# A change to a kernel

A Trainium2 kernel in raw Bass. Each change is traced through the code before it is run; then its result is given, and at the end why.

## The inputs

From the reference program:

~~~python
kernel_name = 'mk_gnn_ffn_d1_gnn_r32_88c1e4'
~~~

The reference program's inputs, by name, type and shape:

~~~text
x: float32 [3125, 256]
src: int32 [53125]
dst: int32 [53125]
L0_gnn_weight: float32 [256, 256]
L0_gnn_bias: float32 [256]
L0_ffn_U_i: float32 [256, 256]
L0_ffn_V_i: float32 [256, 256]
L0_ffn_b_i: float32 [256]
L0_ffn_U_f: float32 [256, 256]
L0_ffn_V_f: float32 [256, 256]
L0_ffn_b_f: float32 [256]
L0_ffn_U_c: float32 [256, 256]
L0_ffn_V_c: float32 [256, 256]
L0_ffn_b_c: float32 [256]
L0_ffn_U_o: float32 [256, 256]
L0_ffn_V_o: float32 [256, 256]
L0_ffn_b_o: float32 [256]
~~~

## The kernel

This version passes the check below. Parts that the changes do not touch are left out, as marked.

~~~python
from contextlib import ExitStack
import concourse.bass as bass
from concourse import mybir
F32 = mybir.dt.float32
I32 = mybir.dt.int32
U32 = mybir.dt.uint32
F16 = mybir.dt.float16
ALU = mybir.AluOpType
ACT = mybir.ActivationFunctionType
AX_X = mybir.AxisListType.X
P = 128
EPS = 1e-5
NODE_BLOCK = 125
RUN = 5
WINDOWS = 125
HOT_WINDOWS = 4
# ... lines 17 to 23 stand in the diff
def kernel_body(nc, x, src, dst, dst_src, w_gnn, b_gnn, U_i, V_i, b_i, U_c, V_c, b_c, U_o, V_o, b_o, out):
    N, D = x.shape
    E = src.shape[0]
    H = U_i.shape[1]
    DH = D // P
    HH = H // P
    CHUNKS = N // STEPS
    NB = NODE_BLOCK
    BLOCKS = N // NB
    GROUPS_S = STEPS // RUN
    EDGE_ROWS = 125
    EDGE_COLS = E // EDGE_ROWS
    ROW_PARTS = 5
    ROW_LEN = EDGE_COLS // ROW_PARTS
    WIN_EDGES = P
    NW = GROUPS_S * WINDOWS
    WIN_BATCHES = GROUPS_S
    WIN_ROWS = CHUNKS
    KEYS = RUN * BLOCKS
    GROUPS = -(-NW // HOT_WINDOWS)
    KEYS_WIDE = GROUPS * HOT_WINDOWS
    LINE = 2 * D + 2
    MT = 3 * HH
    G_RUN = 8
    X_CHUNK = 5
    COLS = [(0, (CHUNKS + 1) // 2), ((CHUNKS + 1) // 2, CHUNKS)]
    assert N == CHUNKS * STEPS == BLOCKS * NB and CHUNKS == NB <= P and STEPS == RUN * GROUPS_S
    assert D == DH * P and H == HH * P and D == H and BLOCKS == STEPS and WINDOWS == CHUNKS
    assert EDGE_COLS % 2 == 1 and NW == WIN_BATCHES * WIN_ROWS and 4 * KEYS <= 512 and KEYS <= P
    assert E == EDGE_ROWS * ROW_PARTS * ROW_LEN and BLOCKS % X_CHUNK == 0
    h_dram = nc.dram_tensor("h_dram", (N, LINE), F16, kind="Internal").ap()
    x1_dram = nc.dram_tensor("x1_dram", (N, D), F32, kind="Internal").ap()
    ORDER_S = [(FIRST_GROUP + g) % GROUPS_S for g in range(GROUPS_S)]
    ORDER = [RUN * s + r for s in ORDER_S for r in range(RUN)]
    with ExitStack() as ctx:
        def sb(name, shape, dt=F32):
            return ctx.enter_context(nc.sbuf_tensor(name, shape, dt))
        def ps(name, shape, dt=F32):
            return ctx.enter_context(nc.psum_tensor(name, shape, dt))
        def sem(name):
            return ctx.enter_context(nc.semaphore(name))
        x_sb = sb("x_sb", [NB, BLOCKS, D])
        COUNTS_AT = 3 * RUN * MT * CHUNKS
        COUNTS_LEN = RUN * BLOCKS * P // 2
        gx_flat = sb("gx", [P, COUNTS_AT + COUNTS_LEN])
        gx = gx_flat[:, 0:STEPS * MT * CHUNKS].rearrange("p (s m k) -> p s m k", s=STEPS, m=MT)
        at = [0]
        def early(parts, n, dt=F32):
            a = gx_flat[0:parts, at[0]:at[0] + n]
            at[0] += n
            return a if dt == F32 else a.bitcast(dt)
        z = early(NB, 4 * D).rearrange("p (b d) -> p b d", b=4)
        zT = early(P, 3 * DH * NB, F16).rearrange("p (b c d n) -> p b c d n", b=3, c=2, d=DH)
        w_sb = early(P, DH * D + D)
        dst_rows = early(EDGE_ROWS, EDGE_COLS, I32)
        assert at[0] <= RUN * MT * CHUNKS
        at[0] = RUN * MT * CHUNKS
        U_sb = early(P, DH * 3 * H).rearrange("p (d n h) -> p d n h", d=DH, n=3)
        V_sb = early(P, HH * 3 * H).rearrange("p (d n h) -> p d n h", d=HH, n=3)
        inside = early(P, KEYS_WIDE)
        low_key = early(P, KEYS_WIDE)
        assert at[0] <= COUNTS_AT
# ... lines 86 to 89 left out
        before = early(EDGE_ROWS, -(-ROW_PARTS * NW // 2), F16)[:, 0:ROW_PARTS * NW].rearrange("p (q w) -> p q w", q=ROW_PARTS)
# ... lines 91 to 111 left out
        h_start = sb("h_start", [P, HH, CHUNKS])
        C_START = RUN
        c_st = sb("c_st", [P, RUN + 1, HH, CHUNKS])
# ... lines 115 to 155 left out
        h16 = sb("h16", [P, 2, HH, CHUNKS], F16)
# ... lines 157 to 169 left out
        gate = sb("gate", [P, 2, MT, n_half])
# ... lines 171 to 175 left out
        gate_w, ig_w, hc_w, tc_w = whole(gate, MT), whole(ig, HH), whole(hc, HH), whole(tc, HH)
# ... lines 177 to 190 left out
        EDGES_FIRST = 4
        def edges_at(a, b):
            to, at_col = (bank[2 + a], b) if b < EDGES_FIRST else (bank[7], a)
            return to[:, at_col * WIN_ROWS:(at_col + 1) * WIN_ROWS]
# ... lines 195 to 245 left out
        line_stored = sem("line_stored")
# ... lines 247 to 261 left out
        e_ps = sem("e_ps")
        e_gate = sem("e_gate")
        e_hc = sem("e_hc")
# ... lines 265 to 268 left out
        e_h = sem("e_h")
        e_lo = sem("e_lo")
# ... lines 271 to 305 left out
        POST = DONE - HIDDEN
# ... lines 307 to 310 left out
        def c_before(t):
            return C_START if slot_of(t) == 0 else slot_of(t) % RUN
# ... lines 313 to 316 left out
        def h_before(t):
            return h_start[:, :, :] if slot_of(t) == 0 else h_after(t - 1)
        def h_after(t):
            if ends_round(t):
                return h_start[:, :, :]
            return h_states[:, slot_of(t), :, :]
# ... lines 323 to 336 left out
        assert FULL == HIDDEN
# ... lines 338 to 351 left out
        UNITS = MT // 2
# ... lines 353 to 365 left out
        E_SEED, E_PRODUCTS, E_GATE, E_OUT, E_OUT_GATE, E_TANH, E_CELL, E_STATE = 1, 5, 6, 11, 12, 15, 16, 25
        E_LOW = 26
        LAST_PARTS = {E_SEED: 0, E_PRODUCTS: 1, E_GATE: 2, E_CELL: 3, E_OUT: 4, E_OUT_GATE: 5, E_TANH: 6, E_STATE: 8,
                      E_LOW: 10}
        LAST_TURNS = {21: 609, 22: 620, 23: 631}
        FULL_PARTS = {E_SEED: 637, E_PRODUCTS: 638, E_LOW: 640, E_GATE: 641, E_CELL: 642, E_OUT: 643, E_OUT_GATE: 644,
                      E_TANH: 644, E_STATE: 646}
        def early_turn(w, part):
            for t in range(1, HIDDEN + 1):
                if t == FULL:
                    at = FULL_PARTS[part]
                else:
                    at = LAST_TURNS[t] + LAST_PARTS[part] if t in LAST_TURNS else (t + 3) * BLOCKS + 5 + part
                if w == at:
                    return t
            return 0
# ... lines 382 to 413 left out
        def _(sp):
# ... lines 415 to 428 left out
            sp.dma_start(h_dram.rearrange("(j p) f -> p j f", p=NB), line).then_inc(line_stored, 16)
# ... lines 430 to 443 left out
            def general_blocks():
# ... lines 445 to 451 left out
                sp.wait_ge(gx_ready, MT * (len(BATCHES) + BLOCKS))
# ... lines 453 to 461 left out
        def _(pool):
# ... lines 463 to 467 left out
                           base=RUN * FIRST_GROUP, channel_multiplier=0,
                           allow_small_or_imprecise_dtypes=True).then_inc(iotas, 1)
            nc.gpsimd.iota(row_thr[:, n_later * CHUNKS:NW], pattern=[[RUN, GROUPS_S - n_later], [STEPS, CHUNKS]],
                           base=0, channel_multiplier=0, allow_small_or_imprecise_dtypes=True).then_inc(iotas, 1)
            nc.gpsimd.iota(col_thr[:, 0:n_later], pattern=[[RUN, n_later]], base=RUN * FIRST_GROUP,
                           channel_multiplier=STEPS, allow_small_or_imprecise_dtypes=True).then_inc(iotas, 1)
            nc.gpsimd.iota(col_thr[:, n_later:GROUPS_S], pattern=[[RUN, GROUPS_S - n_later]], base=0,
                           channel_multiplier=STEPS, allow_small_or_imprecise_dtypes=True).then_inc(iotas, 1)
            nc.gpsimd.memset(ones[:, :], 1.0).then_inc(consts, 1)
            nc.gpsimd.memset(ident[:, :], 0.0).then_inc(ident_zero, 1)
            pool.wait_ge(ident_zero, 1)
            nc.gpsimd.affine_select(out=ident[:, :], in_=ident[:, :], compare_op=ALU.not_equal, fill=1.0, base=0,
                                    pattern=[[-1, P]], channel_multiplier=1).then_inc(consts, 1)
            nc.gpsimd.iota(iota[:, :, :], pattern=[[1, P], [0, 2]], base=0, channel_multiplier=0,
                           allow_small_or_imprecise_dtypes=True).then_inc(consts, 1)
            nc.gpsimd.memset(ones16[:, :], 1.0).then_inc(consts, 1)
            nc.gpsimd.memset(ones_col[:, :], 1.0).then_inc(consts, 1)
            nc.gpsimd.memset(ones_row[:, :], 1.0).then_inc(consts, 1)
            nc.gpsimd.memset(kp[:, GROUPS - 1, :, HOT_WINDOWS - kp_last:HOT_WINDOWS], -1.0).then_inc(consts, 1)
            nc.gpsimd.memset(counts[0][:, :, :, NB:P], 0.0).then_inc(consts, 1)
            nc.gpsimd.memset(line[:, :, 2 * D:LINE], 1.0).then_inc(consts, 1)
            pool.wait_ge(rows_known, 1)
            for b in range(WIN_BATCHES):
                pool.indirect_dma_start(
                    win_rows[:, b, :], None, dst.rearrange("(r c) -> r c", c=ROW_LEN),
                    bass.IndirectOffsetOnAxis(ap=row_i[:, b:b + 1].bitcast(U32), axis=0),
                ).then_inc(win_rows_in[b], 16)
            pool.wait_ge(starts_known, 1)
            for b in range(WIN_BATCHES):
                pool.indirect_dma_start(
                    win_edges[:, b, :, :].rearrange("p e a -> p (e a)"), None, dst_src,
                    bass.IndirectOffsetOnAxis(ap=start_i[:, b:b + 1].bitcast(U32), axis=0),
                ).then_inc(win_edges_in[b], 16)
            for in_ in win_edges_in:
                pool.wait_ge(in_, 16)
            nc.gpsimd.tensor_copy(win_edges_f, win_edges.rearrange("p b e a -> p a b e")).then_inc(edges_f, 1)
            weights_seq = [0]
            def halve(w, by):
                nc.gpsimd.tensor_scalar(w, w, by, None, ALU.mult).then_inc(halved, 1)
                weights_seq[0] += 1
            pool.wait_ge(weights_in, 16 * 9)
            for n in (0, 2):
                halve(U_sb[:, :, n, :], 0.5)
                halve(gb[:, n, :], 0.5)
                halve(V_sb[:, :, n, :], 0.25)
            halve(V_sb[:, :, 1, :], 0.5)
            nc.gpsimd.memset(c_st[:, :, :, :], 0.0).then_inc(e_start, 1)
            nc.gpsimd.memset(h16[:, 0, :, :], 0.0).then_inc(e_start, 1)
            roots = [0]
            def root(turn, j):
                y, t, v = rstd[:, j:j + 1], newton[:, j:j + 1], var_eps[:, j:j + 1]
                def link(ins):
                    roots[0] += 1
                    ins.then_inc(root_seq, 1)
                    pool.wait_ge(root_seq, roots[0])
                pool.wait_ge(guess_ready, turn + 1)
                for three in (3.0, 12.0):
                    link(nc.gpsimd.tensor_scalar(t, y, v, y, ALU.mult, ALU.mult))
                    link(nc.gpsimd.tensor_scalar(y, t, -three, y, ALU.add, ALU.mult))
                link(nc.gpsimd.tensor_scalar(t, y, v, y, ALU.mult, ALU.mult))
                link(nc.gpsimd.tensor_scalar(t, t, -0.5 / 4096.0, 1.5 / 16.0, ALU.mult, ALU.add))
                nc.gpsimd.tensor_tensor(y, y, t, ALU.mult).then_inc(root_ready, 1)
# ... lines 530 to 540 stand in the diff
                    early_old_part(j - 2)
                elif 1 <= j - 3 <= HIDDEN and j != BLOCKS + 1:
                    early_old_part(j - 3)
                if j - 1 < BLOCKS - 1:
                    root(j - 1, ORDER[j - 1])
            def low_part(q, h, seen):
                c0, c1 = COLS[q]
                pool.wait_ge(h_ready[q], seen)
                pool.wait_ge(hi_ready[q], seen)
                nc.gpsimd.tensor_tensor(h16[:, 1, :, c0:c1], h[:, :, c0:c1], h16[:, 0, :, c0:c1],
                                        ALU.subtract).then_inc(lo_ready[q], 1)
            def old_part(q, h, c):
# ... lines 553 to 559 stand in the diff
                    if n - 1 + q > 0:
                        pool.wait_ge(c_ready[1 - q], n - 1 + q)
                    if n > 1:
                        pool.wait_ge(h_ready[q], n - 1)
                    old_part(q, h_before(t), c_before(t))
            def general_block(j):
                if j == 0:
                    pool.wait_ge(line_stored, 16)
                    pool.wait_ge(g_rows_ready, 1)
                def one(e, b):
                    turn = e + j * EDGE_COLS
                    if not isinstance(e, int) or turn >= 2:
                        pool.wait_ge(g_used, turn - (0 if isinstance(e, int) and e == 0 else 1))
                        pool.sem_inc(waits_passed)
                    nc.gpsimd.tensor_copy(g_src_now[:, b:b + 1], g_src[:, bass.ds(e, 1)]).then_inc(g_src_copied, 1)
                    pool.wait_ge(g_src_copied, turn + 1)
                    pool.sem_inc(waits_passed)
                    pool.indirect_dma_start(
                        g_rows[:, b, :], None, h_dram,
                        bass.IndirectOffsetOnAxis(ap=g_src_now[:, b:b + 1].bitcast(U32), axis=0),
                    ).then_inc(g_rows_in[j // G_RUN][b], 16)
                tiles_of(pool, one)
                root(BLOCKS + j, j)
            def general_blocks():
                for j in range(BLOCKS):
                    general_block(j)
            def run_round(done, starts):
                pool.wait_ge(start_ready, starts)
                pool.sem_inc(waits_passed)
                def step(seen, before, after, c):
                    old_part(0, before, c)
                    low_part(1, before, seen)
                    old_part(1, before, c)
                    low_part(0, after, seen + 1)
                low_part(0, h_start[:, :, :], done + starts)
                for r in range(RUN):
                    step(done + (starts + r), h_states[:, r - 1, :, :] if r else h_start[:, :, :],
                         h_states[:, r, :, :], r if r else C_START)
                with pool.Fori(1, GROUPS_S) as s:
                    for r in range(RUN):
                        step(s * RUN + (done + (starts + r)), h_step(s * RUN + (r - 1)), h_step(s * RUN + r), r)
            where_far(pool, general_blocks, run_round, None)
        @block.scalar
        def _(act):
            act.dma_start(w_sb[:, 0:DH * D].rearrange("p (d h) -> p d h", d=DH),
                          w_gnn.rearrange("(a p) h -> p a h", p=P)).then_inc(w_in, 16)
            with nc.allow_non_contiguous_dma("bias to every partition"):
                act.dma_start(w_sb[:, DH * D:(DH + 1) * D], b_gnn.partition_broadcast(P)).then_inc(w_in, 16)
            x_steps = x.rearrange("(c t) d -> c t d", t=STEPS)
            for c in range(1, BLOCKS // X_CHUNK, 2):
                js = slice(c * X_CHUNK, (c + 1) * X_CHUNK)
                act.dma_start(x_sb[:, js, :], x_steps[:, js, :]).then_inc(x_in[c], 16)
            sqrts = [0]
            def deviation(j0, j1):
                sqrts[0] += 1
                act.wait_ge(var_ready, sqrts[0])
                nc.scalar.activation(sd[:, j0:j1], var_eps[:, j0:j1], ACT.Sqrt).then_inc(sqrt_ready, 1)
            def first_norm(j):
                act.wait_ge(rstd_ready, j // X_CHUNK + 1)
                if j >= 4:
                    act.wait_ge(zT_ps, j - 3)
                nc.scalar.activation(z[:, j % 4, :], x_sb[:, j, :], ACT.Identity, bias=shift[:, j:j + 1],
# ... lines 622 to 641 left out
                if i == HOT_WINDOWS - 1 and g >= 2:
                    act.wait_ge(sum_ps, RUN * (g - 1))
                n0, n = i - last, last + 1
                nc.scalar.activation(counts[g % 2][:, :, :, n0:n0 + n],
                                     ps_count[group % 3][0:NB, 0:n * KEYS].rearrange(
                                         "p (n r t) -> p r t n", n=n, r=RUN),
                                     ACT.Copy).then_inc(counted, 1)
            deviation(0, X_CHUNK)
            for c in range(BLOCKS // X_CHUNK):
                for j in range(c * X_CHUNK, (c + 1) * X_CHUNK + (2 if (c + 1) * X_CHUNK == BLOCKS else 0)):
                    if j == 0:
                        act.wait_ge(scales_ready, 1)
                        nc.scalar.activation(W16[:, 0, :, :],
                                             w_sb[:, 0:DH * D].rearrange("p (d h) -> p d h", d=DH), ACT.Copy,
                                             scale=w_scale[:, 0:1]).then_inc(w_hi, 1)
                    if j == 0:
                        first_norm(0)
                    if j % X_CHUNK == 2 and (c + 2) * X_CHUNK <= BLOCKS:
                        deviation((c + 1) * X_CHUNK, (c + 2) * X_CHUNK)
                    if j + 1 < BLOCKS:
                        first_norm(j + 1)
                    if j < BLOCKS:
                        act.wait_ge(zT_ps, j + 1)
                        if j >= 3:
                            act.wait_ge(line_ps, j - 2)
                        nc.scalar.activation(zT[:, j % 3, 0, :, :],
                                             bank[5 + j % 2][:, 0:DH * NB].rearrange("p (d n) -> p d n", d=DH),
                                             ACT.Copy).then_inc(zT_hi, 1)
                    if j >= 2:
                        act.wait_ge(line_ps, j - 1)
                        nc.scalar.activation(line[:, j - 2, D:2 * D], bank[(j - 2) % 2][0:NB, 0:D], ACT.Copy
                                             ).then_inc(line_hi, 1)
                    if j == TURN_KEYS:
                        copy_keys()
                    for k in first_hots(j - 1):
                        counts_out(HOT_WINDOWS * k + HOT_WINDOWS - 1)
            tile = 0
            def gates_out(at, n):
                nonlocal tile
                if tile == 0:
                    act.wait_ge(gx_scales_ready, 2)
                act.wait_ge(gx_ps, tile // 2 + 1)
                for half in range(2):
                    m = tile % MT
                    nc.scalar.activation(
                        gx[:, at:at + n, m, :],
                        gates_bank(tile // 2)[:, half * TB * NB:half * TB * NB + n * NB].rearrange(
                            "p (s k) -> p s k", s=n),
                        ACT.Identity, bias=gb[:, m // HH, m % HH:m % HH + 1],
                        scale=gx_scale[:, 0:1]).then_inc(gx_ready, 1)
                    tile += 1
            def early_seed(t, m0, m1):
                if m0 == 0:
                    if t == 1:
                        act.wait_ge(bits_early, 1)
                    else:
                        act.wait_ge(e_gate, 2 * (t - 1))
                    act.wait_ge(gx_ready, MT * (batch_of(at_gx(t))[0] + 1))
                else:
                    act.wait_ge(e_gate, 2 * t - 1)
                nc.scalar.activation(ps_early[:, 0:(m1 - m0) * CHUNKS].rearrange("p (m k) -> p m k", k=CHUNKS),
                                     gx[:, at_gx(t), m0:m1, :], ACT.Copy).then_inc(e_seed, 1)
            def early_gate(t, m0, m1):
                act.wait_ge(e_ps, 2 * t - (1 if m0 == 0 else 0))
                nc.scalar.activation(gate_w[:, m0:m1, :],
                                     ps_early[:, 0:(m1 - m0) * CHUNKS].rearrange("p (m k) -> p m k", k=CHUNKS),
                                     ACT.Tanh, scale=w_unscale[:, 2:3]).then_inc(e_gate, 1)
            def early_tanh(t):
                of, to = early_cols(t)
                act.wait_ge(e_c, t)
                nc.scalar.activation(tc_w[:, :, of], c_st[:, c_after(t), :, to], ACT.Tanh, scale=0.5).then_inc(e_tc, 1)
            for k in range(first_hots(BLOCKS + 1).start, OUTS):
                counts_out(min(HOT_WINDOWS * (k + 1), WINDOWS) - 1)
            UV_HIGH = (56, 62, 68, 74, 80, 86)
            for w in range(PLACES_END):
                if w + WINDOWS < NW:
                    counts_out(w + WINDOWS)
                if w in UV_HIGH:
                    if w == UV_HIGH[0]:
                        act.wait_ge(scales_ready, 2)
                    n, u, w_from, w16 = uv_parts[UV_HIGH.index(w)]
                    nc.scalar.activation(w16[:, 0, :, n * H:(n + 1) * H], w_from[:, :, n, :], ACT.Copy,
                                         scale=w_scale[:, 1 + u:2 + u]).then_inc(uv_hi, 1)
                t = early_turn(w, E_SEED)
                if t:
                    early_seed(t, 0, 2 * HH)
                t = early_turn(w, E_GATE)
                if t:
                    early_gate(t, 0, 2 * HH)
                    early_seed(t, 2 * HH, MT)
                t = early_turn(w, E_OUT_GATE)
                if t:
                    early_gate(t, 2 * HH, MT)
                t = early_turn(w, E_TANH)
                if t:
                    early_tanh(t)
                for _, (j0, j1), u in gates_at(w, out=True):
                    gates_out(j0, j1 - j0)
                t = block_at(w, HIGH_AT)
                if t is not None:
                    act.wait_ge(z2T_ps, t + 1)
                    batch, at_b = batch_of(t)
                    if batch >= 2 and at_b == 0:
                        act.wait_ge(gx_ps, UNITS * (batch - 1))
                    nc.scalar.activation(z2T[:, batch % 2, 0, :, at_b, :],
                                         ps_zT[:, 0:DH * NB].rearrange("p (d n) -> p d n", d=DH),
                                         ACT.Copy).then_inc(z2T_hi, 1)
            assert tile == MT * len(BATCHES)
            def seed_ig(q, s):
                c0, c1 = COLS[q]
                n = c1 - c0
                nc.scalar.activation(ps_g[q][:, 0:2 * HH * n].rearrange("p (m k) -> p m k", k=n),
                                     gx[:, bass.ds(s, 1), 0:2 * HH, c0:c1], ACT.Copy).then_inc(ig_seed[q], 1)
            def seed_o(q, s):
                c0, c1 = COLS[q]
                n = c1 - c0
                nc.scalar.activation(ps_x[q][:, 0:HH * n].rearrange("p (m k) -> p m k", k=n),
                                     gx[:, bass.ds(s, 1), 2 * HH:MT, c0:c1], ACT.Copy).then_inc(o_seed[q], 1)
            def gate_ig(q, turn):
                c0, c1 = COLS[q]
                n = c1 - c0
                act.wait_ge(ig_ps[q], turn)
                nc.scalar.activation(gate[:, q, 0:2 * HH, 0:n],
                                     ps_g[q][:, 0:2 * HH * n].rearrange("p (m k) -> p m k", k=n), ACT.Tanh,
                                     scale=w_unscale[:, 2:3]).then_inc(ig_gate[q], 1)
            def gate_o(q, turn):
                c0, c1 = COLS[q]
                n = c1 - c0
                act.wait_ge(o_ps[q], turn)
                nc.scalar.activation(gate[:, q, 2 * HH:MT, 0:n],
                                     ps_x[q][:, 0:HH * n].rearrange("p (m k) -> p m k", k=n), ACT.Tanh,
                                     scale=w_unscale[:, 2:3]).then_inc(o_gate[q], 1)
            def cell_tanh(q, turn, c, c0, c1):
                act.wait_ge(c_ready[q], turn)
                nc.scalar.activation(tc[:, q, :, 0:c1 - c0], c_st[:, c, :, c0:c1], ACT.Tanh,
                                     scale=0.5).then_inc(tc_ready[q], 1)
            act.wait_ge(bits_set, 1)
            act.wait_ge(gx_ready, MT * len(BATCHES))
            for q in range(2):
                seed_ig(q, at_gx(HIDDEN + 1))
                seed_o(q, at_gx(HIDDEN + 1))
            for t in range(HIDDEN + 1, DONE + 1):
                n = t - HIDDEN
# ... lines 785 to 805 left out
            def general_blocks():
                for j in range(BLOCKS):
                    general_block(j)
                act.wait_ge(gx_ready, MT * (len(BATCHES) + BLOCKS))
# ... lines 810 to 842 left out
        def _(pe):
# ... lines 844 to 850 left out
            def turn_tops(n0, n1, to, times):
                pe.wait_ge(w_max_ready, times)
                for n in range(n0, n1):
                    mm = nc.tensor.transpose(to[0:1, (n - n0) * P:(n - n0 + 1) * P], w_max[:, n:n + 1], ident[:, :])
                mm.then_inc(w_max_turned, 1)
            def spread_tops(n0, n1, to, times):
                pe.wait_ge(w_max_one, times)
                nc.tensor.matmul(to[:, 2 * P:2 * P + n1 - n0], ones_row[:, :], w_one[:, n0:n1], start=True, stop=True
# ... lines 859 to 879 left out
            def keep_busy(n, to):
                for _ in range(n):
                    nc.tensor.matmul(to[:, 0:2 * P], iota[:, :, 0], iota[:, :, :].rearrange("p n g -> p (n g)"),
# ... lines 883 to 930 left out
            def gates_x(n_blocks, buf, turned):
# ... lines 932 to 941 left out
                for half in range(2):
                    m = tile % MT
# ... lines 944 to 950 left out
            def early_products(t, m0, m1):
                pe.wait_ge(e_seed, 2 * t - (1 if m0 == 0 else 0))
                if m0 == 0:
# ... lines 954 to 957 left out
                whole_ig = t == FULL and m0 == 0
                parts = PRODUCTS[:1] if t < SHARP else PRODUCTS[:2] if t < FULL or whole_ig else PRODUCTS
                for v_part, h_part in parts:
                    mm = early_product(m0, m1, v_part, h_part)
                if not whole_ig:
                    mm.then_inc(e_ps, 1)
            def early_product(m0, m1, v_part, h_part):
                for m in range(m0, m1):
                    for d in range(HH):
                        mm = nc.tensor.matmul(ps_early[:, (m - m0) * CHUNKS:(m - m0 + 1) * CHUNKS],
                                              V16[:, v_part, d, m * P:(m + 1) * P], h16[:, h_part, d, :], start=False,
                                              stop=(d == HH - 1), skip_group_check=True)
                return mm
            def early_low():
                pe.wait_ge(e_lo, 1)
                early_product(0, 2 * HH, *PRODUCTS[2]).then_inc(e_ps, 1)
            def set_bits():
                for q, (c0, c1) in enumerate(COLS):
                    for to, m in ((ps_g[q], 2 * HH), (ps_x[q], HH)):
                        mm = nc.tensor.matmul(to[:, 0:m * (c1 - c0)], V16[:, 0, 0, 0:P],
                                              V16[:, 0, 0, 0:m * (c1 - c0)], start=True, stop=True)
                mm.then_inc(bits_set, 1)
            for w in range(PLACES_END):
# ... lines 981 to 990 left out
                t = early_turn(w, E_PRODUCTS)
                if t:
                    early_products(t, 0, 2 * HH)
                if w == FULL_PARTS[E_LOW]:
                    early_low()
                t = early_turn(w, E_OUT)
                if t:
                    early_products(t, 2 * HH, MT)
# ... lines 999 to 1021 left out
            def multiply(q, m0, m1, to, part, last):
# ... lines 1023 to 1025 left out
                for m in range(m0, m1):
                    for d in range(HH):
                        mm = nc.tensor.matmul(
                            to[:, (m - m0) * n:(m - m0 + 1) * n], V16[:, v_part, d, m * P:(m + 1) * P],
                            h16[:, h_part, d, c0:c1], start=False,
                            stop=(last and d == HH - 1), skip_group_check=True)
                return mm
            def full_products(q, turn, hi_seen, lo_seen):
                pe.wait_ge(ig_seed[q], turn)
                if isinstance(hi_seen, int) and hi_seen == 0:
                    pe.wait_ge(e_hi, HIDDEN)
# ... lines 1037 to 1041 left out
                for part in PRODUCTS[:2]:
                    multiply(q, 2 * HH, MT, ps_x[q], part, False)
                if isinstance(hi_seen, int) and hi_seen == 0:
                    pe.wait_ge(e_lo, 2)
# ... lines 1046 to 1048 left out
                multiply(q, 2 * HH, MT, ps_x[q], PRODUCTS[2], True).then_inc(o_ps[q], 1)
# ... lines 1050 to 1059 left out
            for t in range(HIDDEN + 1, DONE + 1):
                n = t - HIDDEN
                for q in range(2):
                    full_products(q, n, n - 1, n)
                    for step, d in out_parts(t, q):
                        turn_out(step, d, LAST_ROUND + step + 1 - HIDDEN)
            pe.wait_ge(near_ready, 1)
            nc.tensor.matmul(ps_one[0:1, 0:1], near[:, :], ones[:, 0:1], start=True, stop=True).then_inc(near_ps, 1)
            def general_block(j):
# ... lines 1069 to 1092 left out
                pe.wait_ge(gx_ready, MT * (len(BATCHES) + j + 1))
# ... lines 1094 to 1111 left out
        def _(dve):
# ... lines 1113 to 1125 left out
            def rounded(t):
                link(nc.vector.tensor_scalar(t, t, ROUND, None, ALU.add))
                link(nc.vector.tensor_scalar(t, t, ROUND, None, ALU.subtract))
            def floor_of(to, t, n):
                link(nc.vector.tensor_scalar(to, t, 1.0 / n, -(n - 1) / (2.0 * n), ALU.mult, ALU.add))
                rounded(to)
# ... lines 1132 to 1144 left out
            link(nc.vector.tensor_scalar(row_f, bank[7][0:WIN_ROWS, 0:WIN_BATCHES], 1.0, 0.0, ALU.subtract, ALU.max))
# ... lines 1146 to 1194 left out
            def split_bias():
# ... lines 1196 to 1198 left out
                link(nc.vector.tensor_tensor(b_parts[:, 1, :], b_scaled[:, :], b_parts[:, 0, :], ALU.subtract))
# ... lines 1200 to 1215 left out
            def edge_places(k):
# ... lines 1217 to 1220 left out
                elif k == 1:
                    link(nc.vector.tensor_scalar(edge_chunk, edge_chunk, ROUND, None, ALU.add))
                    nc.vector.tensor_scalar(edge_chunk, edge_chunk, ROUND, None, ALU.subtract).then_inc(edges_placed, 1)
                elif k == 2:
                    link(nc.vector.tensor_tensor(edge_key, win_edges_f[:, 0, :, :],
                                                 col_thr.unsqueeze(2).to_broadcast([WIN_ROWS, WIN_BATCHES, WIN_EDGES]),
                                                 ALU.subtract))
# ... lines 1228 to 1252 left out
            nc.vector.scalar_tensor_tensor(out=W16[:, 1, :, :],
                                           in0=w_sb[:, 0:DH * D].rearrange("p (d h) -> p d h", d=DH),
                                           scalar=w_scale[:, 0:1], in1=W16[:, 0, :, :], op0=ALU.mult,
                                           op1=ALU.subtract).then_inc(w_split, 1)
            split_bias()
            def zT_low(t):
                dve.wait_ge(zT_hi, t + 1)
                nc.vector.tensor_tensor(zT[:, t % 3, 1, :, :],
                                        bank[5 + t % 2][:, 0:DH * NB].rearrange("p (d n) -> p d n", d=DH),
                                        zT[:, t % 3, 0, :, :], ALU.subtract).then_inc(zT_ready, 1)
# ... lines 1263 to 1268 left out
            for j in range(BLOCKS + 4):
# ... lines 1270 to 1277 left out
                if j >= 4:
                    t = j - 4
                    dve.wait_ge(line_hi, t + 1)
                    nc.vector.tensor_tensor(line[:, t, 0:D], bank[t % 2][0:NB, 0:D], line[:, t, D:2 * D],
                                            ALU.subtract).then_inc(line_ready, 1)
# ... lines 1283 to 1310 left out
            def last_root(j):
                y, t, v = rstd[:, j:j + 1], newton[:, j:j + 1], var_eps[:, j:j + 1]
                dve.wait_ge(guess_ready, BLOCKS)
                for three in (3.0, 12.0):
                    link(nc.vector.tensor_scalar(t, y, v, y, ALU.mult, ALU.mult))
                    link(nc.vector.tensor_scalar(y, t, -three, y, ALU.add, ALU.mult))
                link(nc.vector.tensor_scalar(t, y, v, y, ALU.mult, ALU.mult))
                link(nc.vector.tensor_scalar(t, t, -0.5 / 4096.0, 1.5 / 16.0, ALU.mult, ALU.add))
                dve.wait_ge(root_ready, BLOCKS - 1)
                nc.vector.tensor_tensor(y, y, t, ALU.mult).then_inc(root_ready, 1)
            def second_norm(j, turn):
                if turn == BLOCKS - 1:
                    last_root(j)
                dve.wait_ge(root_ready, turn + 1)
                if turn >= 2:
                    dve.wait_ge(z2T_ps, turn - 1)
                nc.vector.tensor_scalar(z2[:, turn % 2, :], x_sb[:, j, :], mv[:, j, 0:1], rstd[:, j:j + 1],
                                        ALU.subtract, ALU.mult).then_inc(z2_ready, 1)
            def second_low(turn, buf, pos):
                dve.wait_ge(z2T_hi, turn + 1)
                nc.vector.tensor_tensor(z2T[:, buf, 1, :, pos, :],
                                        ps_zT[:, 0:DH * NB].rearrange("p (d n) -> p d n", d=DH),
                                        z2T[:, buf, 0, :, pos, :], ALU.subtract).then_inc(z2T_ready, 1)
            def count_covered():
                def key_test(to, value, op):
                    link(nc.vector.tensor_scalar(to.rearrange("p (k g) -> p k g", g=HOT_WINDOWS), kp[:, :, KEY, :],
                                                 value, None, op))
                key_test(inside, 0.0, ALU.is_ge)
                key_test(low_key, float(KEYS), ALU.is_lt)
                link(nc.vector.tensor_tensor(inside, inside, low_key, ALU.mult))
                nc.vector.tensor_reduce(covered[:, :], inside, AX_X, ALU.add).then_inc(covered_ready, 1)
            def uv_extreme(n, w):
                if n == 1:
                    dve.wait_ge(halved, 7)
                extreme(n, w[:, :, :, :].rearrange("p d n h -> p (d n h)"))
            weights_work = {2: lambda: uv_extreme(1, U_sb),
                            14: lambda: uv_extreme(2, V_sb),
                            15: lambda: largest(1, 3),
                            32: lambda: top(1, 3, ps_zT, 2),
                            50: lambda: scales(1, 3, 13, ps_zT, 2),
                            52: lambda: x_scales(),
                            145: count_covered}
            def early_cell(t):
                dve.wait_ge(e_gate, 2 * t - 1)
                nc.vector.scalar_tensor_tensor(out=ig_w, in0=gate_w[:, 0:HH, :], scalar=1.0,
                                               in1=gate_w[:, HH:2 * HH, :], op0=ALU.add, op1=ALU.mult
                                               ).then_inc(e_ig, 1)
                dve.wait_ge(e_hc, t)
                dve.wait_ge(e_ig, t)
                of, to = early_cols(t)
                nc.vector.scalar_tensor_tensor(out=c_st[:, c_after(t), :, to], in0=hc_w[:, :, of], scalar=0.5,
                                               in1=ig_w[:, :, of], op0=ALU.mult, op1=ALU.add).then_inc(e_c, 1)
            def early_state(t):
                dve.wait_ge(e_tc, t)
                of, to = early_cols(t)
                state = nc.vector.scalar_tensor_tensor(out=h16[:, 0, :, to], in0=gate_w[:, 2 * HH:MT, of], scalar=1.0,
                                                       in1=tc_w[:, :, of], op0=ALU.add, op1=ALU.mult)
                if not ends_round(t):
                    state.then_inc(e_hi, 1)
                    return
                state.then_inc(e_start, 1)
# ... lines 1372 to 1385 stand in the diff
                if (w + WINDOWS) % HOT_WINDOWS == 0 and k < GROUPS:
                    one_hots(k)
                if w in weights_work:
                    weights_work[w]()
                b = block_at(w, FINISH_AT)
                if b is not None:
                    finish(ORDER[b], b)
                b = block_at(w, NORM_AT)
                if b is not None:
                    second_norm(ORDER[b], b)
                b = block_at(w, LOW_AT)
                if b is not None:
                    batch, at_b = batch_of(b)
                    second_low(b, batch % 2, at_b)
                if w in UV_LOW:
                    n = UV_LOW[w]
                    m, u, w_from, w16 = uv_parts[n]
                    dve.wait_ge(uv_hi, n + 1)
                    nc.vector.scalar_tensor_tensor(out=w16[:, 1, :, m * H:(m + 1) * H], in0=w_from[:, :, m, :],
                                                   scalar=w_scale[:, 1 + u:2 + u],
                                                   in1=w16[:, 0, :, m * H:(m + 1) * H], op0=ALU.mult,
                                                   op1=ALU.subtract).then_inc(uv_split, 1)
                t = early_turn(w, E_CELL)
                if t:
                    early_cell(t)
# ... lines 1411 to 1418 stand in the diff
                dve.wait_ge(ig_gate[q], turn)
                nc.vector.scalar_tensor_tensor(out=ig[:, q, :, 0:n], in0=gate[:, q, 0:HH, 0:n], scalar=1.0,
                                               in1=gate[:, q, HH:2 * HH, 0:n], op0=ALU.add, op1=ALU.mult
                                               ).then_inc(ig_ready[q], 1)
            def cell(q, turn, c, c0, c1):
                dve.wait_ge(ig_ready[q], turn)
                nc.vector.scalar_tensor_tensor(out=c_st[:, c, :, c0:c1], in0=hc[:, q, :, 0:c1 - c0], scalar=0.5,
                                               in1=ig[:, q, :, 0:c1 - c0], op0=ALU.mult, op1=ALU.add
                                               ).then_inc(c_ready[q], 1)
            def state(q, to, n):
                return nc.vector.scalar_tensor_tensor(out=to, in0=gate[:, q, 2 * HH:MT, 0:n], scalar=1.0,
                                                      in1=tc[:, q, :, 0:n], op0=ALU.add, op1=ALU.mult)
            def state_next(q, t):
                c0, c1 = cols_after(t, q)
                n = c1 - c0
                h = h_after(t)
                dve.wait_ge(tc_ready[q], t - HIDDEN)
                if not ends_round(t):
                    state(q, h16[:, 0, :, c0:c1], n).then_inc(hi_ready[q], 1)
                    state(q, h[:, :, c0:c1], n).then_inc(h_ready[q], 1)
                    return
                dve.wait_ge(o_ps[q], t - HIDDEN)
                if q == 0:
                    counted_edge(nc.vector.memset(h16[:, 0, :, 0:1], 0.0))
                    counted_edge(state(0, h[:, :, c0:c1], n))
                    counted_edge(state(0, h16[:, 0, :, c0:c1 - 1], n - 1))
                else:
                    counted_edge(state(1, h16[:, 0, :, c0:c1], n))
                    counted_edge(nc.vector.tensor_copy(h16[:, 0, :, c0 - 1:c0], h[:, :, c0 - 1:c0]))
                dve.wait_ge(edge_set, edges_set[0])
                nc.vector.sem_inc(hi_ready[q], 1)
                if q == 0:
                    nc.vector.sem_inc(h_ready[0], 1)
                else:
                    state(1, h[:, :, c0:c1], n).then_inc(h_ready[1], 1)
            def state_low(q, t):
                c0, c1 = COLS[q]
                dve.wait_ge(h_ready[q], t - HIDDEN)
                dve.wait_ge(hi_ready[q], t - HIDDEN)
                nc.vector.tensor_tensor(h16[:, 1, :, c0:c1], h_after(t)[:, :, c0:c1], h16[:, 0, :, c0:c1],
                                        ALU.subtract).then_inc(lo_ready[q], 1)
            edges_set = [0]
            def counted_edge(ins):
                ins.then_inc(edge_set, 1)
                edges_set[0] += 1
            outs = [0]
            def add_out(step, d):
                n = outs[0]
                outs[0] += 1
                dve.wait_ge(hT_ready, n + 1)
                cols = slice(d * P, (d + 1) * P)
                nc.vector.scalar_tensor_tensor(out=x_sb[:, step, cols], in0=ps_out[n % len(ps_out)][0:CHUNKS, 0:P],
                                               scalar=0.5, in1=x_sb[:, step, cols], op0=ALU.mult, op1=ALU.add
                                               ).then_inc(out_ready, 1)
            dve.wait_ge(sum_ps, BLOCKS)
            link(nc.vector.memset(h_start[:, :, 0:1], 0.0))
            for q in range(2):
                nc.vector.sem_inc(lo_ready[q], 1)
            for t in range(HIDDEN + 1, DONE + 1):
                n = t - HIDDEN
                def cell_after(q):
                    cell(q, n, c_after(t), *cols_after(t, q))
                if t == LAST_ROUND + 2:
                    dve.wait_ge(x1_stored, 16 * GROUPS_S)
                for q in range(2):
# ... lines 1484 to 1486 left out
                    elif q == 1 and t < DONE:
# ... lines 1488 to 1492 left out
                    elif q == 1:
                        for half in range(2):
                            dve.wait_ge(c_ready[half], n)
                        counted_op(nc.vector.tensor_tensor(gap[:, 1, :, :], c_st[:, c_after(DONE), :, 0:CHUNKS - 1],
                                                           c_st[:, C_START, :, 1:CHUNKS], ALU.subtract))
# ... lines 1498 to 1507 left out
            link(nc.vector.tensor_tensor(gap[:, 0, :, :], h_after(DONE)[:, :, 0:CHUNKS - 1],
                                         h_start[:, :, 1:CHUNKS], ALU.subtract))
# ... lines 1510 to 1519 left out
            def general_block(j):
# ... lines 1521 to 1533 left out
                dve.wait_ge(gx_ready, MT * (len(BATCHES) + j + 1))
            def general_blocks():
# ... lines 1536 to 1551 left out
                nc.vector.memset(c_st[:, :, :, :], 0.0).then_inc(starts_zero, 1)
                dve.wait_ge(starts_zero, 2)
                linked[0], seq[0] = dve_seq, chain
            def run_round(done, starts):
# ... lines 1556 to 1559 left out
                for q, (c0, c1) in enumerate(COLS):
                    k0 = max(c0, 1)
                    nc.vector.tensor_copy(h_start[:, :, k0:c1], last[:, :, k0 - 1:c1 - 1]).then_inc(h_ready[q], 1)
                nc.vector.tensor_copy(c_st[:, C_START, :, 1:CHUNKS], c_st[:, STEPS % RUN, :, 0:CHUNKS - 1]
                                      ).then_inc(start_ready, 1)
                for q, (c0, c1) in enumerate(COLS):
                    dve.wait_ge(h_ready[q], done + starts)
                    nc.vector.tensor_scalar(h16[:, 0, :, c0:c1], h_start[:, :, c0:c1], 1.0, None, ALU.mult
# ... lines 1568 to 1570 left out
                def step(q, turn, h, c):
# ... lines 1572 to 1575 left out
                    state(q, h16[:, 0, :, c0:c1], c1 - c0).then_inc(hi_ready[q], 1)
# ... lines 1577 to 1613 left out
~~~

## The check

Each version is built for the chip and then run in the instruction-level simulator with its race detector on. The run must end, and the outputs must be finite and agree with the reference within bounds. A version can fail by a data race, a semaphore race, a deadlock, NaN or inf, wrong values, a read of memory that it has not written, or a refusal by the build. The simulator fills memory that was never written with NaN and refuses most reads of bytes that still belong to an earlier tile.

## Change 1, to the kernel above

~~~diff
--- before.py
+++ after.py
@@ -17,7 +17,7 @@
 STEPS = 25
 FIRST_GROUP = 2
 HIDDEN = 24
-SHARP = 22
+SHARP = 21
 FULL = 24
 STATE_TOL = 2.0 ** -18
 RSQRT_GUESS = 0x5F3759DF
@@ -530,11 +530,11 @@
             def early_old_part(t):
                 if t == 1:
                     pool.wait_ge(e_start, 2)
-                elif t == FULL:
-                    pool.wait_ge(e_h, 1)
+                elif t >= SHARP:
+                    pool.wait_ge(e_h, t - SHARP + 1)
                 else:
                     pool.wait_ge(e_hi, t - 1)
-                nc.gpsimd.tensor_tensor(hc_w, h_before(t) if t == FULL else h16[:, 0, :, :], c_st[:, c_before(t), :, :], ALU.mult).then_inc(e_hc, 1)
+                nc.gpsimd.tensor_tensor(hc_w, h_start[:, :, :] if t >= SHARP else h16[:, 0, :, :], c_st[:, c_before(t), :, :], ALU.mult).then_inc(e_hc, 1)
             for j in range(1, HIDDEN + 4):
                 if j == BLOCKS:
                     early_old_part(j - 3)
@@ -553,7 +553,7 @@
                 c0, c1 = COLS[q]
                 nc.gpsimd.tensor_tensor(hc[:, q, :, 0:c1 - c0], h[:, :, c0:c1], c_st[:, c, :, c0:c1], ALU.mult
                                         ).then_inc(hc_ready[q], 1)
-            pool.wait_ge(e_h, 2)
+            pool.wait_ge(e_h, HIDDEN - SHARP + 2)
             for t in range(HIDDEN + 1, DONE + 1):
                 n = t - HIDDEN
                 for q in range(2):
@@ -1372,14 +1372,17 @@
                 nc.vector.memset(h16[:, 0, :, 0:1], 0.0).then_inc(e_start, 1)
                 dve.wait_ge(e_start, 4)
                 nc.vector.sem_inc(e_hi, 1)
-            def early_sharp(t):
-                k = t - FULL + 2
-                dve.wait_ge(line_stored, 16)
-                nc.vector.scalar_tensor_tensor(out=h_after(t), in0=gate_w[:, 2 * HH:MT, :], scalar=1.0, in1=tc_w,
+            def early_exact(t):
+                if t == HIDDEN:
+                    dve.wait_ge(line_stored, 16)
+                to = h_after(t) if t == HIDDEN else h_start[:, :, :]
+                nc.vector.scalar_tensor_tensor(out=to, in0=gate_w[:, 2 * HH:MT, :], scalar=1.0, in1=tc_w,
                                                op0=ALU.add, op1=ALU.mult).then_inc(e_h, 1)
+                if t + 1 < FULL:
+                    return
                 dve.wait_ge(e_hi, t)
-                dve.wait_ge(e_h, k)
-                nc.vector.tensor_tensor(h16[:, 1, :, :], h_after(t), h16[:, 0, :, :], ALU.subtract).then_inc(e_lo, 1)
+                dve.wait_ge(e_h, t - SHARP + 2)
+                nc.vector.tensor_tensor(h16[:, 1, :, :], to, h16[:, 0, :, :], ALU.subtract).then_inc(e_lo, 1)
             UV_LOW = {64: 0, 71: 1, 77: 2, 83: 3, 90: 4, 97: 5}
             for w in range(PLACES_END):
                 k = (w + WINDOWS) // HOT_WINDOWS + HOTS_AHEAD
@@ -1411,8 +1414,11 @@
                 t = early_turn(w, E_STATE)
                 if t:
                     early_state(t)
-                if w in (LAST_TURNS[FULL - 1] + LAST_PARTS[E_LOW], FULL_PARTS[E_STATE]):
-                    early_sharp(FULL - 1 if w < FULL_PARTS[E_STATE] else FULL)
+                t = early_turn(w, E_LOW)
+                if SHARP - 1 <= t < FULL:
+                    early_exact(t)
+                if w == FULL_PARTS[E_STATE]:
+                    early_exact(FULL)
             def new_part(q, turn):
                 n = COLS[q][1] - COLS[q][0]
                 dve.wait_ge(hc_ready[q], turn)
~~~

### Trace

1. The diff, hunk by hunk.
   - Constant: `SHARP` goes from 22 to 21. PE's `early_products` reads it.
   - Pool `early_old_part`: for `t >= SHARP` it waits on `e_h` and reads `h_start`, where only `t == FULL` used `h_before(t)` before.
   - Pool, before the turn loop: the `e_h` wait becomes `HIDDEN - SHARP + 2`.
   - DVE: `early_sharp` becomes `early_exact`, which writes `h_start` for t < 24 and `h_after(24)` for t = 24. The `e_lo` part runs only from t = 23, and the `line_stored` wait only at 24.
   - DVE place loop: `early_exact` is called at the `E_LOW` place for turns 20 to 23, and at `FULL_PARTS[E_STATE]` for 24.

2. Places, with BLOCKS = 25. For t = 20 (not in `LAST_TURNS`), `(t + 3) * BLOCKS + 5 + part` gives state at 575+5+25 = 605 and low at 606. For t = 21, 22 and 23 low comes at 619, 630 and 641. For t = 24 `early_turn(w, E_LOW)` matches 640, but `SHARP - 1 <= t < FULL` rejects it; 646 calls `early_exact(FULL)`. States of 21, 22 and 23 stand at 617, 628 and 639, so each exact follows its state. A place with no match returns 0, which is rejected too.

3. `e_h` counts. Exact(20) makes it 1, 21 makes 2, 22 makes 3, 23 makes 4 and 24 makes 5. Pool waits `t - SHARP + 1`: 1, 2, 3 and 4 for t = 21 to 24. The later Pool wait is 24-21+2 = 5. The DVE's own wait `t - SHARP + 2` is 4 at t = 23 and 5 at t = 24. All agree, and DVE is the only printed incrementer. `e_lo` still goes up twice, at 23 and 24, matching `pe.wait_ge(e_lo, 1)` and `pe.wait_ge(e_lo, 2)`.

4. `h_start` as a buffer. It is `[P, HH, CHUNKS]` F32 in SBUF, legal for DVE output and Pool input, and exact(20) writes all of it before Pool's first read at t = 21 (`e_h` 1). Is it overwritten too early? Exact(21) comes after `early_cell(21)`, which has `dve.wait_ge(e_hc, t)`, and `e_hc` 21 is completion of Pool's read. The same holds for 22 and 23. Successive DVE writes are ordered through that same path. Later `nc.vector.memset(h_start[:, :, 0:1], 0.0)` follows `early_cell(24)`, which waited `e_hc` 24. Exact(23)'s own read of `h_start` increments `e_lo`, and the PE low product leading to `e_gate` 47 waits for it; `early_cell(24)` waits for that gate. Closed.

5. Values. Pool multiplies the old cell by the unrounded h(t-1), in the same scaling as `h16` (both use gate+1 times tanh). For t = 21 PE adds one more product because `t < SHARP` is false. Precision can only improve here. `h_after(24)` is still written after `line_stored`, and `h_after(23)` is no longer read in the printed early turns: Pool's t = 24 read is now `h_start`. Closed.

6. Deadlock. Pool's old part of 21 now needs exact(20) at place 606 rather than state(20) at 605. Pool's `root(23)` stands behind it at j = 24, and DVE `second_norm` of turn 23 needs that root. A cycle would need that norm to fall at exactly place 606, where norms precede `E_LOW` in the loop body. The lines defining `NORM_AT` are left out. The PE products for turn 24 wait for `e_lo` 1 as before. No cycle shows.

7. Inputs of the added instruction: `in0=gate_w[:, 2 * HH:MT, :]` and `in1=tc_w`. They are produced before `early_state(t)`, which waited `e_tc` t. When are they overwritten?
   - `tc_w`: `early_tanh(t+1)` waits `e_c` t+1, from `early_cell(t+1)`, which waits `e_hc` t+1. Pool's old part waited `e_h` for exact(t). Ordered.
   - The out gate: ACT's `early_gate(t+1, 2 * HH, MT)` writes `gate_w[:, 2 * HH:MT, :]`. Its printed wait is `act.wait_ge(e_ps, 2 * t - (1 if m0 == 0 else 0))`, so `e_ps` 42 for turn 21.

8. Does `e_ps` 42 imply that exact(20) has finished reading? It comes from PE's `early_products(21, 16-side m0 = 2 * HH)`, which waits `e_seed` 42. That seed waits `e_gate` 41, which waits `e_ps` 41, from PE's first half of turn 21. Its state operand is `h16[:, 0]`, whose producer `early_state(20)` increments `e_hi` 20. Exact(20) is issued after `early_state(20)`, one place later, so that increment says nothing about it. `e_h` is waited only by Pool and DVE in the printed lines. Pool's result `e_hc` 21 goes to `early_cell(21)`, whose `e_c` gates only the tanh, and ACT issues that after the out gate (part 6 after part 5). So the path from `h16` to the out gate bypasses exact(20).

   Correction of notation: the half in that call is simply `m0 = 2 * HH`, and nothing else depends on it.

9. Does another path order it? The waits of `early_products` at lines 954 to 957 are left out; no printed use suggests an `e_h` or `e_lo` wait there. For turn 24 the path did exist: `whole_ig` withholds `e_ps` until `early_low`, which waits `e_lo` 1, incremented after exact(23)'s first instruction. That covered the only early exact read before turn 24 in the old code. The later turns have the same cover: `state(q, h[:, :, c0:c1], n)` feeds `h_ready`, then `lo_ready`. With `t + 1 < FULL` returning early, t = 20, 21 and 22 make no `e_lo`, and `PRODUCTS[:2]` for turns 21 to 23 wait for none.

10. Incidental order from block work: ACT at `HIGH_AT` waits `z2T_ps`, which depends on DVE norms. Such a wait would have to fall between places 606 and 614, again between 619 and 625, and again between 630 and 636. Those offsets are left out. The Trainium skill says that engines are unsynchronized except through semaphores, and that unsynchronized concurrent access to one memory is a hazard. Three windows would all need a chance crossing.

11. Timing makes the overlap unlikely in one run, since PE products, ACT gates and a seed lie between. A race detector based on ordering still sees an unordered read by DVE and write by ACT of `gate_w[:, 2 * HH:MT, :]`.

12. Weighing: the counts, `h_start`, `tc_w` and the values close. Deadlock needs an unseen place to be exactly 606. The unclosed access is exact(t)'s read of the out gate against `early_gate(t+1, 2 * HH, MT)` for t = 20 to 22, first at turn 21. The forecast is a data race there, with doubt because the left-out places could order it.

Verdict before the run: it fails with a data race (chance of passing: 42 in 100).

### Result

The version failed with a data race.

~~~text
RaceCondition: Single-core race (core 0)
WRITE(gate) without proper synchronization with prior op READ(gate) which is DVE instruction #646, but this WRITE is only synchronized with DVE instructions through #645.
Prior Instruction I-17817 : DVE TensorScalarPtr out=[dt.float32@h_start_set:[[250, 128], [1, 250]]] in=[dt.float32@gate_set+500:[[756, 128], [1, 250]], 1, dt.float32@tc_set:[[252, 128], [1, 250]]] op0=AluOpType.add reverse0=False op1=AluOpType.mult reverse1=False apply_transpose=False is_tensor_scalar_addr=False is_scalar_tensor_tensor=True is_tensor_tensor_scan=False negate_second_output=False  update:S[e_h]++1
Current Instruction I-4106 : ACT Activation wait:S[e_ps]>=42 out=[dt.float32@gate_set+500:[[756, 128], [1, 250]]] in=[dt.float32@bank7_set:[[512, 128], [1, 250]], 0, dt.float32@w_unscale_set+2:[[3, 128], [1, 1]], 0] func=ActivationFunctionType.Tanh  update:S[e_gate]++1
~~~

## Trying a fix

Steps 7 and 8 found this: ACT's `e_ps` 42 out-gate write at `gate` + 500 lacks order after exact(20)'s read, DVE #646. Turn 23 shares the slip. ACT must wait `e_h` before its write; waiting in `early_gate` covers each turn without delaying PE's products.

~~~diff
--- before.py
+++ after.py
@@ -704,4 +704,6 @@
             def early_gate(t, m0, m1):
                 act.wait_ge(e_ps, 2 * t - (1 if m0 == 0 else 0))
+                if m0 > 0 and t >= SHARP:
+                    act.wait_ge(e_h, t - SHARP + 1)
                 nc.scalar.activation(gate_w[:, m0:m1, :],
                                      ps_early[:, 0:(m1 - m0) * CHUNKS].rearrange("p (m k) -> p m k", k=CHUNKS),
~~~

Exact(t - 1) brings `e_h` to t - SHARP + 1, so the out gates of turns 21 to 24 wait for counts 1 to 4. The next increment needs `e_tc` t, which ACT issues after this wait, so no uncounted increment races. Exact(20) to exact(23) stand at earlier places than these gates, so a cycle looks unlikely. The remaining doubt is a second fault in `h_start` or in left-out lines. Chance of passing: 88 in 100.

The patched version passed the check.

The pass confirms that the added waits order turns 21 to 23 and that the rest holds in the simulator; nothing was run on a chip. The patch cures the fault. Its wait for 4 at turn 24 repeats order from `e_lo` 1. It gives up overlap of exact(t - 1) with the next out gate. "Without delaying PE's products" holds only for the products of the same turn: the next turn's products wait `e_seed`, whose seed waits that gate's `e_gate`, so a gate held back can hold them back too.

## Why change 1 failed

The deciding rule is the message's, and the Trainium skill's architecture page supports it: engines are ordered only by semaphores, and unsynchronized access to one memory is a real hazard.

Before the change `early_sharp` ran only for turns 23 and 24. The gate after 23 was covered by `early_low`, and `early_exact` for turns 20 to 22 now returns before any `e_lo`.

On a chip there is no ordering here either; whether the long PE and ACT path between hides it is not run.

The trace in hindsight. Steps 7 and 8 decided it and hold, and step 9 found what had protected turn 23. Steps 9 and 10 rested on left-out lines (the waits in `early_products`, and `HIGH_AT`); the message settles both for turn 21, since neither orders the pair. Turn 23 is likely the same, as the run stopped at the first. The deadlock weighed in step 6 does not occur in the patched version, whose Pool and DVE order is the same.

To carry over. When a reader of a buffer is added, check that the buffer's next writer is ordered after it, by a wait on its increment or through a chain of waits that includes its completion. A semaphore raised by an earlier reader on the same engine says nothing about the later one.
